# A change to a kernel

A Trainium2 kernel in raw Bass for eight cores. Each change is traced through the code before it is run; then its result is given, and at the end why.

## The inputs

From the reference program:

~~~python
kernel_name = 'mk_sandwich_d1_jaxref_r8_49f40a'
~~~

The reference program's inputs, by name, type and shape, before any split over the cores:

~~~text
L0_attn_x: float32 [8, 512, 128]
L0_attn_w_qkv: float32 [128, 6144]
L0_attn_w_out: float32 [1024, 128]
L0_ffn_router_W: float32 [128, 15]
L0_ffn_router_b: float32 [15]
L0_ffn_sW1: float32 [128, 128]
L0_ffn_sb1: float32 [128]
L0_ffn_sW2: float32 [128, 128]
L0_ffn_sb2: float32 [128]
L0_ffn_eW1: float32 [15, 128, 128]
L0_ffn_eb1: float32 [15, 128]
L0_ffn_eW2: float32 [15, 128, 128]
L0_ffn_eb2: float32 [15, 128]
~~~

## The kernel

This version passes the check below. Parts that the changes do not touch are left out, as marked.

~~~python
from contextlib import ExitStack
import concourse.bass as bass
from concourse import mybir
CORES = 8
P = 128
S, D = 512, 128
H = 8
NT = S // P
E = 15
EA = E + 1
EP = 16
TOPK = 3
SCALE = float(D) ** -0.5
EPS = 1e-5
MASKED = -1e30
BIG = 3e38
# ... lines 17 to 19 left out
HALVES = [(0, NT // 2), (NT // 2, NT)]
# ... lines 21 to 24 left out
UNITS = [full(0), full(1)] + [half_of_two(n, h, h + 1) for n in range(2) for h in range(2, H, 2)]
NU = len(UNITS)
HALF_DONE = [max(u for u in range(NU) if any(lo <= t < hi for _, t in UNITS[u])) for lo, hi in HALVES]
LAST = NU - 1
assert HALF_DONE == [NU - 4, LAST]
def runs_of(u):
    heads = [h for h, _ in UNITS[u]]
    return [(h, heads.index(h), heads.index(h) + heads.count(h)) for h in sorted(set(heads))]
def first_slots(u):
    return [c for c, (_, t) in enumerate(UNITS[u]) if t == 0]
# ... lines 35 to 38 left out
def groups_of(u):
    groups = []
    for c in rows_of(u):
        if groups and UNITS[u][c][1] == 0:
            groups[-1].append(c)
        else:
            groups.append([c])
    return groups
def p_place(u, c, j):
    t, first = UNITS[u][c][1], UNITS[u][0][1]
    if len(runs_of(u)) == 1:
        return (NT - 1) * j + t
    return (NT - 1) * (c // 2) + j + t if first == 0 else 2 * NT * (c // 2) + 2 * j + t - first
P_TILES = 4 * NT
GROUP0 = [sum(len(groups_of(w)) for w in range(u)) for u in range(NU + 1)]
def attends_of(u):
    last = groups_of(u)[-1]
    every = [(run, j) for run in runs_of(u) for j in range(UNITS[u][run[2] - 1][1] + 1)]
# ... lines 57 to 65 stand in the diff
    after_expert = {0: [("x1_normalise", 1)], 3: [("x1_turned", 1)], 7: [("logits", 1)],
                    9: [("exp_gates", 1), ("gates", 1)], 10: [("top_gates", 1)], 12: [("add_shared", 0)],
                    13: [("gates_turned", 1)], 14: [("gate_bias", 1)]}
    steps = [("att_moved", 1, 0)]
    for e in range(EARLY_HIDDEN, E):
        steps.append(("hidden", 0, e))
# ... lines 72 to 91 stand in the diff
                   [("hidden", 0, 2), ("hidden", 0, 3), ("exp_gates", 0, 0), ("gates", 0, 0)],
# ... lines 93 to 101 stand in the diff
    return slice(t * P, (t + 1 if to is None else to) * P)
def castle_moe(nc, x, w_qkv, w_out, router_w, router_b, s_w1, s_b1, s_w2, s_b2, e_w1, e_b1, e_w2, e_b2, out):
    ALU, ACT, AX = mybir.AluOpType, mybir.ActivationFunctionType, mybir.AxisListType
    ctx = ExitStack()
    with ctx:
        def sb(name, shape, dt=F32):
            return ctx.enter_context(nc.sbuf_tensor(name, shape, dt))
        vu = sb("vu", [P, NT, H * D])
        hidden = vu[:, :, :].rearrange("p t n -> p (t n)").rearrange("p (e n) -> p e n", e=EA)
        vp_hi, vp_lo = sb("vp_hi", [P, NT - 1, H * D], F32R), sb("vp_lo", [P, NT - 1, H * D], F32R)
        MID_TILE, LAST_TILE = (hi - 1 for _, hi in HALVES)
        vp_whole = {MID_TILE: sb("vp_mid", [P, H * D]), LAST_TILE: sb("vp_last", [P, H * D])}
# ... lines 114 to 122 left out
        w_raw = dict(vu=work[:, 5 * 1024:6 * 1024], qu=work[:, 6 * 1024:7 * 1024],
                     **{n: vu[:, t, :] for t, n in enumerate(["ku", "q", "k", "v"])})
# ... lines 125 to 142 left out
        ffn, result, normed, x1, shared, weighed = (late[:, n * S:(n + 1) * S].rearrange("p (t n) -> p t n", t=NT) for n in range(6))
# ... lines 144 to 148 left out
        w2 = sb("w2", [P, EA, D])
# ... lines 150 to 152 left out
        rb = sb("rb", [P, E])
# ... lines 154 to 162 left out
        stats, mv = sb("stats", [P, NT, 6]), sb("mv", [P, NT, 2])
        var_eps, rstd, half_power = sb("var_eps", [P, NT]), sb("rstd", [P, NT]), sb("half_power", [P, NT])
        y_t, y_hi, y_lo = xn_t, qu_hi, qu_lo
        top, route_sum, route_inv = sb("top", [P, NT]), sb("route_sum", [P, NT]), sb("route_inv", [P, NT])
        N_MAX = 8
        logits, gates = sb("logits", [P, NT, E]), sb("gates", [P, NT, E + N_MAX - TOPK])
        top8, chosen, others = sb("top8", [P, NT, N_MAX]), sb("chosen", [P, NT, N_MAX]), sb("others", [P, NT, E + N_MAX - TOPK])
        cw, cw_t = sb("cw", [P, NT, EA]), sb("cw_t", [EA, S])
        bank = [ctx.enter_context(nc.psum_tensor(f"bank{n}", [P, 512], F32)) for n in range(8)]
        b_att, b_q, b_u, b_la = bank[0], bank[1], bank[2], bank[3]
        b_rows, b_pt = bank[4:6], bank[6:8]
        N_VALUES = 16
        VALUE_BANK = [0, 1, 0, 1, 5, 4, 7, 5, 7, 0, 4, 5, 1, 7, 6, 0]
        VALUES_V = [1, 3] + list(range(8, 15))
# ... lines 177 to 184 stand in the diff
            wt_made wt_moved_a wt_moved_v prod_made prod_hi prod_lo wu_hi_made wu_lo_made w1_hi_made w1_lo_made
            mid_made silu_zeroed b1_made b1_moved
            xn_ready xt_made xhi_made xlo_made xt_whole val_made val_hi val_moved_a val_moved_v
            q_made u_made qhi_made qlo_made u_moved uhi_made quku_made tanh_la la_made su_made tanh_made silu_made silu_masked
# ... lines 189 to 195 stand in the diff
                at = p_place(u, slots[-1], 0) * P
                yield dst[:, at:at + 2 * P], src[:, 0:2 * P]
                return
            at = 0
            for c in sorted(slots):
                tiles, place = UNITS[u][c][1] + 1, p_place(u, c, 0)
                n = min(tiles, NT - 1)
                step = p_place(u, c, 1) - place
                first = min(place, P_TILES - step * n)
                blocks = dst[:, first * P:(first + step * n) * P].rearrange("p (j q) -> p j q", j=n)
                yield (blocks[:, :, (place - first) * P:(place - first + 1) * P],
                       src[:, at:at + n * P].rearrange("p (j q) -> p j q", j=n))
# ... lines 208 to 220 left out
        def p_bank(u, g):
            return (b_pt[0], b_pt[1], b_q, b_pt[0] if u == LAST else b_u)[g]
        block = ctx.enter_context(nc.Block())
        xv = x.rearrange("(t p) d -> p t d", p=P)
        ov = out.rearrange("(t p) d -> p t d", p=P)
# ... lines 226 to 232 left out
        def _(sp):
            sp.dma_start(x_in[:, :, :], xv).then_inc(s["x_loaded"], 16)
            for n in order[0:2] + ["vu"] + order[2:]:
                sp.dma_start(w_raw[n], w_qkv[:, QKVS[n] * 1024:(QKVS[n] + 1) * 1024]).then_inc(s["w_" + n], 16)
            sp.dma_start(wo_raw[:, :, :], w_out.rearrange("(h p) n -> p h n", p=P)).then_inc(s["wo_loaded"], 16)
            sp.dma_start(w1_raw[:, 0:E, :], e_w1.rearrange("e d n -> d e n")).then_inc(s["ffn_loaded"], 16)
            sp.dma_start(w1_raw[:, E, :], s_w1).then_inc(s["ffn_loaded"], 16)
            sp.dma_start(w2[:, 0:E, :], e_w2.rearrange("e d n -> d e n")).then_inc(s["ffn_loaded"], 16)
            sp.dma_start(w2[:, E, :], s_w2).then_inc(s["ffn_loaded"], 16)
            sp.dma_start(b1_raw[0:E, :], e_b1).then_inc(s["ffn_loaded"], 16)
            sp.dma_start(b1_raw[E:EA, :], s_b1.rearrange("(a n) -> a n", a=1)).then_inc(s["ffn_loaded"], 16)
            sp.dma_start(b2[0:E, :], e_b2).then_inc(s["ffn_loaded"], 16)
# ... lines 245 to 254 stand in the diff
            g.memset(ident[:, :], 0.0).then_inc(s["consts_made"], 1)
            g.memset(quarter[:, :, :], 0.25).then_inc(s["consts_made"], 1)
            g.memset(chosen[:, :, TOPK:N_MAX], -1.0).then_inc(s["consts_made"], 1)
            g.memset(gates[:, :, E:], -1.0).then_inc(s["consts_made"], 1)
            g.memset(rw[:, E:EP], 0.0).then_inc(s["consts_made"], 1)
            g.memset(cw[:, :, E:EA], 1.0).then_inc(s["consts_made"], 1)
            g.memset(half_power[:, :], -0.5).then_inc(s["consts_made"], 1)
            pool.wait_ge(s["consts_made"], 7)
            g.affine_select(out=ident[:, :], in_=ident[:, :], compare_op=ALU.not_equal, fill=1.0, base=0,
                            pattern=[[-1, P]], channel_multiplier=1).then_inc(s["consts_made"], 1)
            g.affine_select(out=quarter[:, :, :], in_=quarter[:, :, :], compare_op=ALU.is_gt, fill=0.0, base=0,
                            pattern=[[0, NT], [-1, P]], channel_multiplier=1).then_inc(s["consts_made"], 1)
            norms = [0]
            def inverse_root(lo, hi):
                norms[0] += 1
                pool.wait_ge(s["var_made"], norms[0])
                g.tensor_tensor(rstd[:, lo:hi], var_eps[:, lo:hi], half_power[:, lo:hi], ALU.pow).then_inc(s["rstd_made"], 1)
# ... lines 272 to 275 left out
            def unit(u):
                for n, c in enumerate(rows_of(u)):
                    if u == LAST - 1 and n == 1:
                        inverse_root(*HALVES[0])
                    pool.wait_ge(s["inv_made"], NT * u + n + 1)
                    g.tensor_scalar(probs(u, c), probs(u, c), row_inv[:, c:c + 1], 1.0,
                                    ALU.mult, ALU.mult).then_inc(s["row_normed"], 1)
                if u + 1 < NU:
                    mask_silu(u + 1)
                if u == LAST - 1:
                    inverse_root(*HALVES[0])
            def join_values(half):
                c = slice(half * 512, half * 512 + 512)
                pool.wait_ge(s["val_moved_v"], VALUES_V.index(8 + 2 * MID_TILE + half) + 1)
                g.tensor_tensor(vp_whole[MID_TILE][:, c], vp_hi[:, MID_TILE, c].bitcast(F32), vp_lo[:, MID_TILE, c].bitcast(F32), ALU.add)\
                    .then_inc(s["mid_made"], 1)
            def join_turned(n):
                t = tile(*HALVES[n])
                pool.wait_ge(s["ylo_made"], n + 1)
                g.tensor_tensor(y_t[:, t], y_hi[:, t].bitcast(F32), y_lo[:, t].bitcast(F32), ALU.add).then_inc(s["y_joined"], 1)
            def split_w1(part):
                pool.wait_ge(s["w1_hi_made"], part + 1)
                e = slice(part * EA // W1_PARTS, (part + 1) * EA // W1_PARTS)
                g.tensor_tensor(w1_lo[:, e, :], w1_raw[:, e, :], w1_hi[:, e, :].bitcast(F32), ALU.subtract)\
                    .then_inc(s["w1_lo_made"], 1)
            def add_shared(n, e):
                lo, hi = HALVES[n]
                k = SHARED_ORDER.index((n, e))
                pool.wait_ge(s["bias_moved"], n + 1)
                pool.wait_ge(s["ye_weighed"], HALF_TILES * (k + 1))
                if k:
# ... lines 307 to 320 stand in the diff
            pool.wait_ge(s["prod_made"], 2 * len(products))
            g.memset(silu_zeros, 0.0).then_inc(s["silu_zeroed"], 1)
            mask_silu(0)
            for u in range(NU):
                unit(u)
                if u < 2:
                    join_values(u)
                elif u < 2 + W1_PARTS:
                    split_w1(u - 2)
                if u == LAST:
                    join_turned(0)
            for stage, n, e in FFN_STEPS:
                if stage in ("att_stats", "x1_stats", "finish"):
                    inverse_root(*HALVES[n])
# ... lines 335 to 343 stand in the diff
            def mm3(dst, a_hi, a_lo, c_hi, c_lo, start=True, stop=True, skip=False):
                mm(dst, a_lo, c_hi, start=start, stop=False, skip_group_check=skip)
                mm(dst, a_hi, c_lo, start=False, stop=False, skip_group_check=skip)
                return mm(dst, a_hi, c_hi, start=False, stop=stop, skip_group_check=skip)
            def value_group(k):
                before = [n for n in range(k) if VALUE_BANK[n] == VALUE_BANK[k]]
                if before:
                    wait_values(before[-1])
                elif VALUE_BANK[k] == VALUE_BANK[1]:
                    pe.wait_ge(s["xlo_made"], 1)
                if k == 12:
# ... lines 355 to 362 left out
            def wait_values(k):
                if k in VALUES_V:
                    pe.wait_ge(s["val_moved_v"], VALUES_V.index(k) + 1)
                else:
                    pe.wait_ge(s["val_moved_a"], VALUES_A.index(k) + 1)
            def project(dst, hi_part, lo_part, u, made):
# ... lines 369 to 371 left out
                last.then_inc(s[made], 1)
            def project_u(u):
                project(b_u, mu_hi, mu_lo, u, "u_made")
            def project_q(u):
                project(b_q, mq_hi, mq_lo, u, "q_made")
            def lookahead_logits(u):
# ... lines 378 to 380 left out
                if len(runs_of(u)) == 1:
                    for c, (_, t) in enumerate(UNITS[u]):
                        last = mm(b_la[:, tile(c)], xn_t[:, tile(t)], qu_t[:, tile(c)], start=True, stop=True)
                else:
                    for c in range(HALF_TILES):
# ... lines 386 to 388 left out
            def lookahead_sum(u):
                pe.wait_ge(s["la_made"], u + 1)
                for c, (h, t) in enumerate(UNITS[u]):
                    last = mm(b_la[:, tile(c)], la_t[:, c, :], vu[:, t, h * D:(h + 1) * D], start=True, stop=True)
                last.then_inc(s["su_made"], 1)
            def score_row(u, n):
# ... lines 395 to 398 left out
                if c in first_slots(u):
                    last = mm(row_place(u, n), q_first[:, first_slots(u).index(c), :], xn_t[:, 0:w], start=True, stop=True)
# ... lines 401 to 403 left out
            def transpose_rows(u, g):
                slots = groups_of(u)[g]
                pe.wait_ge(s["row_normed"], NT * u + rows_of(u).index(slots[-1]) + 1)
# ... lines 407 to 410 left out
                elif g == 3:
# ... lines 412 to 418 left out
            def attend(u, products):
                early, late = attends_of(u) if products else ([], [])
                for (h, a, b), j in products:
# ... lines 422 to 424 left out
                    done = ((h, a, b), j) == late[-1] and u in HALF_DONE
                    if j == UNITS[u][b - 1][1]:
                        if j == MID_TILE:
                            pe.wait_ge(s["mid_made"], 2)
                        last = mm(b_att[:, tile(j)], vp_whole[j][:, c], p_last[u % 2][:, b // HALF_TILES - 1, :],
                                  start=False, stop=done, skip_group_check=True)
                    else:
                        last = mm3(b_att[:, tile(t, t + b - c0)], vp_hi[:, j, c], vp_lo[:, j, c],
                                   p_hi[u % 2][:, at:at + (b - c0) * P], p_lo[u % 2][:, at:at + (b - c0) * P],
                                   start=u == 0 and ((h, a, b), j) == (early + late)[0], stop=done, skip=True)
                    if done:
# ... lines 436 to 501 left out
            def router_logits(n):
                lo, hi = HALVES[n]
                pe.wait_ge(s["y_joined"], n + 1)
                for t in range(lo, hi):
                    last = mm(b_tail[n][:, t * EP:(t + 1) * EP], y_t[:, tile(t)], rw[:, :], start=True, stop=True)
                last.then_inc(s["logits_made"], 1)
            def gates_turned(n):
                lo, hi = HALVES[n]
                pe.wait_ge(s["cw_ready"], n + 1)
                for t in range(lo, hi):
                    last = nc.tensor.transpose(b_tail[n][0:EA, tile(t)], cw[:, t, :], ident[:, :])
                last.then_inc(s["cwt_made"], 1)
            def gate_bias(n):
                lo, hi = HALVES[n]
                pe.wait_ge(s["cwt_moved"], n + 1)
                pe.wait_ge(s["hid_ready"], HIDDEN_ORDER.index((n, E)) + 1)
                for t in range(lo, hi):
                    mm(b_tail[n][:, tile(t)], cw_t[:, tile(t)], b2[:, :], start=True, stop=False)
                    last = mm(b_tail[n][:, tile(t)], hidden[:, E, tile(t - lo)], w2[:, E, :], start=False, stop=True)
                last.then_inc(s["bias_made"], 1)
            def hidden_layer(n, e):
                lo, hi = HALVES[n]
                k, w = HIDDEN_ORDER.index((n, e)), (hi - lo) * P
                if e == E:
                    pe.wait_ge(s["ylo_made"], n + 1)
                    pe.wait_ge(s["w1_lo_made"], W1_PARTS)
                if 0 < k < len(HID_BANK):
                    pe.wait_ge(s["row_maxed"], NT * NU - len(HID_BANK) + k + 1)
                if k >= len(HID_BANK):
# ... lines 531 to 549 stand in the diff
                elif stage == "x1_turned":
                    x1_turned(n)
                elif stage == "logits":
                    router_logits(n)
                elif stage == "gates_turned":
                    gates_turned(n)
                elif stage == "gate_bias":
                    gate_bias(n)
# ... lines 558 to 564 stand in the diff
                if k >= 4:
                    pe.wait_ge(s["wt_moved_a" if k % 2 == 0 else "wt_moved_v"], (k - 4) // 2 + 1)
                for n in range(4):
                    c = (half * 4 + n) * D
                    last = nc.tensor.transpose(bank[4 + k % 4][:, tile(n)], w_raw[order[m]][:, c:c + D], ident[:, :])
                last.then_inc(s["wt_made"], 1)
            def multiply_weights(k):
                _, left, right = products[k // 2]
                half = k % 2
                pe.wait_ge(s["wt_moved_v" if half else "wt_moved_a"], (left if right is None else right) + 1)
                if right is None:
                    pe.wait_ge(s["wo_loaded"], 16)
                if k >= 2:
                    pe.wait_ge(s["prod_lo"], k - 1)
                for n in range(4):
                    h = half * 4 + n
                    rhs = wo_raw[:, h, :] if right is None else w_t[:, right, h * D:(h + 1) * D]
                    last = mm(bank[PRODUCT_BANK[k]][:, tile(n)], w_t[:, left, h * D:(h + 1) * D], rhs, start=True, stop=True)
                last.then_inc(s["prod_made"], 1)
            pe.wait_ge(s["zeros_made"], 1)
            for _ in range(WARM_UP):
                mm(b_att[:, 0:P], p_last[0][:, 0, :], p_last[0][:, 0, :], start=True, stop=True)
# ... lines 587 to 590 left out
            for t in range(NT):
                last = nc.tensor.transpose(b_q[:, tile(t)], xn[:, t, :], ident[:, :])
# ... lines 593 to 636 left out
            for todo in FFN_STEPS:
                ffn_step(*todo)
        @block.scalar
        def _(act):
            a = nc.scalar.activation
            def move_values(k):
# ... lines 643 to 645 left out
                if k < 8:
                    a(vu[:, t, c], value_bank(k)[:, :], ACT.Copy).then_inc(s["val_moved_a"], 1)
                elif k < 14:
                    a(vp_hi[:, t, c], value_bank(k)[:, :], ACT.Copy).then_inc(s["val_hi"], 1)
                else:
                    a(vp_whole[LAST_TILE][:, c], value_bank(k)[:, :], ACT.Copy).then_inc(s["val_moved_a"], 1)
            def move_u(u):
                act.wait_ge(s["u_made"], u + 1)
                if len(runs_of(u)) == 1:
                    a(qu_t[:, :], b_u[:, :], ACT.Copy).then_inc(s["u_moved"], 1)
                else:
                    a(qu_hi[:, :], b_u[:, :], ACT.Copy).then_inc(s["uhi_made"], 1)
            def q_high(u):
                act.wait_ge(s["q_made"], u + 1)
                heads, split = split_queries(u)
                if split < S // heads:
                    a(q_first[:, 0:heads, :], by_head(b_q, heads)[:, :, 0:P], ACT.Copy)
                a(by_head(q_hi, heads)[:, :, S // heads - split:], by_head(b_q, heads)[:, :, S // heads - split:], ACT.Copy)\
                    .then_inc(s["qhi_made"], 1)
            def tanh_logits(u):
                act.wait_ge(s["quku_made"], u + 1)
                a(b_la[:, :], b_la[:, :], ACT.Tanh, scale=0.5).then_inc(s["tanh_la"], 1)
            def tanh_sums(u):
                act.wait_ge(s["su_made"], u + 1)
                a(tanh_su[:, :, :], b_la[:, :].rearrange("p (t q) -> p t q", q=P), ACT.Tanh, scale=-1.0)\
                    .then_inc(s["tanh_made"], 1)
            def exp_row(u, n):
                c = rows_of(u)[n]
                act.wait_ge(s["row_maxed"], NT * u + n + 1)
                a(probs(u, c), probs(u, c), ACT.Exp, bias=neg_max[:, c:c + 1], scale=-1.0,
                  accum_out=row_sum[:, c:c + 1]).then_inc(s["row_exped"], 1)
            def p_high(u, g):
                act.wait_ge(s["pt_made"], GROUP0[u] + g + 1)
                tiles = sum(UNITS[u][c][1] + 1 for c in groups_of(u)[g])
                for c in groups_of(u)[g]:
                    if UNITS[u][c][1] == UNITS[u][-1][1]:
                        a(p_last[u % 2][:, (c + 1) // HALF_TILES - 1, :], p_bank(u, g)[:, tile(tiles - 1)], ACT.Copy)
                for dst, src in p_blocks(p_hi[u % 2], p_bank(u, g), u, groups_of(u)[g]):
                    last = a(dst, src, ACT.Copy)
                last.then_inc(s["pt_hi"], 1)
            def att_moved(n):
                t = tile(*HALVES[n])
                act.wait_ge(s["att_made"], n + 1)
                a(att_t[:, t], b_att[:, t], ACT.Copy).then_inc(s["att_moved"], 1)
            def y_high(n):
                t = tile(*HALVES[n])
                act.wait_ge(s["yt_made"], n + 1)
                a(y_hi[:, t], b_tail[n][:, t], ACT.Copy).then_inc(s["yhi_made"], 1)
# ... lines 694 to 716 left out
            def w1_high(part):
                e = slice(part * EA // W1_PARTS, (part + 1) * EA // W1_PARTS)
                act.wait_ge(s["ffn_loaded"], 16 * 9)
                a(w1_hi[:, e, :], w1_raw[:, e, :], ACT.Copy).then_inc(s["w1_hi_made"], 1)
            def exp_gates(n):
                lo, hi = HALVES[n]
                act.wait_ge(s["logits_shifted"], n + 1)
                a(gates[:, lo:hi, 0:E], logits[:, lo:hi, :], ACT.Exp).then_inc(s["gates_exped"], 1)
            def move_gates(n):
                t = tile(*HALVES[n])
                act.wait_ge(s["cwt_made"], n + 1)
                a(cw_t[:, t], b_tail[n][0:EA, t], ACT.Copy).then_inc(s["cwt_moved"], 1)
            def relu(n, e):
                lo, hi = HALVES[n]
# ... lines 731 to 746 stand in the diff
                a(shared[:, lo:hi, :], b_tail[n][:, tile(lo, hi)].rearrange("p (t n) -> p t n", n=D), ACT.Copy).then_inc(s["bias_moved"], 1)
            def ffn_step(stage, n, e):
                if stage == "att_moved":
                    att_moved(n)
                elif stage == "x1_turned":
                    y_high(n)
                elif stage == "exp_gates":
                    exp_gates(n)
                elif stage == "gates_turned":
                    move_gates(n)
                elif stage == "hidden":
# ... lines 758 to 765 stand in the diff
            def product_high(k):
                act.wait_ge(s["prod_made"], k + 1)
                hi = prod_dst[products[k // 2][0]][0]
                a(hi[:, (k % 2) * 512:(k % 2) * 512 + 512], bank[PRODUCT_BANK[k]][:, :], ACT.Copy,
                  scale=1.0 if k >= 4 else SCALE).then_inc(s["prod_hi"], 1)
            move_weights(0)
            move_weights(2)
            act.wait_ge(s["xt_made"], 1)
            a(xn_hi[:, :], b_q[:, :], ACT.Copy).then_inc(s["xhi_made"], 1)
            act.wait_ge(s["w_vu"], 16)
            a(wu_hi[:, :], w_raw["vu"], ACT.Copy).then_inc(s["wu_hi_made"], 1)
# ... lines 777 to 800 left out
            a(b1[:, :], b_pt[0][:, 0:EA], ACT.Copy).then_inc(s["b1_moved"], 1)
# ... lines 802 to 804 left out
            for todo in LAST_UNIT_STEPS[-1] + FFN_STEPS:
                ffn_step(*todo)
        @block.vector
        def _(dve):
            v = nc.vector
            norms, summed, steps = [0], [0], [0]
            def row_sums(tiles, lo, hi, wait_tile=None):
                norms[0] += 1
                for t in range(lo, hi):
                    if wait_tile:
                        wait_tile(t)
                    v.bn_stats(stats[:, t, :], tiles(t)).then_inc(s["stats_made"], 1)
                    summed[0] += 1
            def row_variances(lo, hi):
                for t in range(lo, hi):
                    dve.wait_ge(s["stats_made"], summed[0] - hi + t + 1)
                    last = v.bn_aggr(mv[:, t, :], stats[:, t, :])
                last.then_inc(s["mv_made"], 1)
                dve.wait_ge(s["mv_made"], norms[0])
                v.tensor_scalar(var_eps[:, lo:hi], mv[:, lo:hi, 1], EPS, None, ALU.add).then_inc(s["var_made"], 1)
            def row_stats(tiles, lo, hi):
                row_sums(tiles, lo, hi)
                row_variances(lo, hi)
            def normalise(dst, tiles, lo, hi):
                dve.wait_ge(s["rstd_made"], norms[0])
                for t in range(lo, hi):
                    last = v.tensor_scalar(dst[:, t, :], tiles(t), mv[:, t, 0:1], rstd[:, t:t + 1], ALU.subtract, ALU.mult)
# ... lines 832 to 834 left out
            def att_tile(t):
                return b_tokens[t // HALF_TILES][:, tile(t)]
            def x1_tile(t):
                return x1[:, t, :]
            def ffn_tile(t):
                return ffn[:, t, :]
            def low_part(dst, src, hi):
                return v.tensor_tensor(dst, src, hi.bitcast(F32), ALU.subtract)
# ... lines 843 to 851 left out
            def p_low(u, g):
                dve.wait_ge(s["pt_hi"], GROUP0[u] + g + 1)
                slots = groups_of(u)[g]
                for (dst, src), (hi, _) in zip(p_blocks(p_lo[u % 2], p_bank(u, g), u, slots), p_blocks(p_hi[u % 2], p_bank(u, g), u, slots)):
                    last = low_part(dst, src, hi)
                last.then_inc(s["pt_moved"], 1)
            def q_low(u):
                dve.wait_ge(s["qhi_made"], u + 1)
                heads, split = split_queries(u)
                low_part(*(by_head(q, heads)[:, :, S // heads - split:] for q in (q_lo, b_q, q_hi))).then_inc(s["qlo_made"], 1)
            def u_low(u):
                if len(runs_of(u)) == 2:
                    dve.wait_ge(s["uhi_made"], sum(len(runs_of(w)) == 2 for w in range(u + 1)))
                    low_part(qu_lo[:, :], b_u[:, :], qu_hi[:, :]).then_inc(s["u_moved"], 1)
            def lookahead(u):
                dve.wait_ge(s["tanh_la"], u + 1)
                v.scalar_tensor_tensor(la_t[:, :, :], b_la[:, :].rearrange("p (t q) -> p t q", q=P), 1.0,
                                       quarter[:, :, :], ALU.add, ALU.mult).then_inc(s["la_made"], 1)
            def silu(u):
                dve.wait_ge(s["tanh_made"], u + 1)
                v.scalar_tensor_tensor(diag[u % 2], tanh_su[:, :, :], 1.0, b_la[:, :].rearrange("p (t q) -> p t q", q=P),
                                       ALU.subtract, ALU.mult).then_inc(s["silu_made"], 1)
            def max_row(u, n):
# ... lines 875 to 877 left out
                v.tensor_tensor_reduce(out=probs(u, c), in0=row_place(u, n), in1=neg_silu[u % 2][:, c, S - w:S],
                                       scale=-1.0, scalar=BIG, op0=ALU.add, op1=ALU.min,
# ... lines 880 to 887 left out
            def att_normalise(n):
                lo, hi = HALVES[n]
                normalise(normed, att_tile, lo, hi).then_inc(s["att_normed"], 1)
                dve.wait_ge(s["att_normed"], n + 1)
                v.tensor_tensor(x1[:, lo:hi, :], normed[:, lo:hi, :], x_in[:, lo:hi, :], ALU.add).then_inc(s["x1_ready"], 1)
            def x1_sums(n):
                dve.wait_ge(s["x1_ready"], n + 1)
                row_sums(x1_tile, *HALVES[n])
            def x1_stats(n):
                x1_sums(n)
                row_variances(*HALVES[n])
# ... lines 899 to 904 left out
            def unit(u):
# ... lines 906 to 908 left out
                if u == LAST:
                    row_variances(*HALVES[0])
# ... lines 911 to 958 left out
            def step(ins):
                ins.then_inc(s["route_step"], 1)
                steps[0] += 1
            def wait_step():
                dve.wait_ge(s["route_step"], steps[0])
            def shift_logits(n):
                lo, hi = HALVES[n]
                wide = [P, hi - lo, E]
                dve.wait_ge(s["logits_made"], n + 1)
                dve.wait_ge(s["rb_loaded"], 16)
                raw = b_tail[n][:, lo * EP:hi * EP].rearrange("p (t e) -> p t e", e=EP)[:, :, 0:E]
                step(v.tensor_tensor(logits[:, lo:hi, :], raw, rb[:, :].unsqueeze(1).to_broadcast(wide), ALU.add))
# ... lines 971 to 973 left out
                v.tensor_tensor(logits[:, lo:hi, :], logits[:, lo:hi, :], top[:, lo:hi].unsqueeze(2).to_broadcast(wide),
                                ALU.subtract).then_inc(s["logits_shifted"], 1)
            def softmax_gates(n):
                lo, hi = HALVES[n]
                dve.wait_ge(s["gates_exped"], n + 1)
                step(v.tensor_reduce(route_sum[:, lo:hi], gates[:, lo:hi, 0:E], AX.X, ALU.add))
# ... lines 980 to 982 left out
                step(v.tensor_tensor(gates[:, lo:hi, 0:E], gates[:, lo:hi, 0:E], route_inv[:, lo:hi].unsqueeze(2).to_broadcast([P, hi - lo, E]), ALU.mult))
            def top_gates(n):
                lo, hi = HALVES[n]
                wait_step()
                for t in range(lo, hi):
                    last = v.max(top8[:, t, :], gates[:, t, 0:E])
                step(last)
                wait_step()
                step(v.tensor_copy(chosen[:, lo:hi, 0:TOPK], top8[:, lo:hi, 0:TOPK]))
                wait_step()
                for t in range(lo, hi):
                    last = v.match_replace(others[:, t, :], chosen[:, t, :], gates[:, t, :], 0.0)
# ... lines 995 to 1040 stand in the diff
                elif stage == "gates":
                    softmax_gates(n)
                elif stage == "top_gates":
                    top_gates(n)
                elif stage == "att_stats":
                    att_stats(n)
                elif stage == "att_normalise":
                    att_normalise(n)
                elif stage == "x1_stats":
                    x1_stats(n)
                elif stage == "x1_normalise":
# ... lines 1052 to 1060 stand in the diff
                    finish(n)
            def move_weights(k):
                dve.wait_ge(s["wt_made"], k + 1)
                v.tensor_copy(w_t[:, k // 2, 512:1024], bank[4 + k % 4][:, :]).then_inc(s["wt_moved_v"], 1)
            def product_low(k):
                dve.wait_ge(s["prod_hi"], k + 1)
                hi, lo = prod_dst[products[k // 2][0]]
                c = slice((k % 2) * 512, (k % 2) * 512 + 512)
                v.scalar_tensor_tensor(lo[:, c], bank[PRODUCT_BANK[k]][:, :], 1.0 if k >= 4 else SCALE,
                                       hi[:, c].bitcast(F32), ALU.mult, ALU.subtract).then_inc(s["prod_lo"], 1)
            v.memset(p_last[0][:, 0, :], 0.0).then_inc(s["zeros_made"], 1)
            dve.wait_ge(s["x_loaded"], 16)
# ... lines 1073 to 1077 left out
            low_part(xn_lo[:, :], b_q[:, :], xn_hi[:, :]).then_inc(s["xlo_made"], 1)
# ... lines 1079 to 1103 left out
            for todo in sum(LAST_UNIT_STEPS[len(groups_of(LAST)) - 1:], []) + FFN_STEPS:
                ffn_step(*todo)
INS = ["x", "w_qkv", "w_out", "router_W", "router_b", "sW1", "sb1", "sW2", "sb2", "eW1", "eb1", "eW2", "eb2"]
def kernel(**inputs):
# ... lines 1108 to 1112 left out
    for n in INS:
        a = np.ascontiguousarray(inputs[("L0_attn_" if n in INS[:3] else "L0_ffn_") + n])
        arrays[f"in_{n}"] = a
        args.append(nc.dram_tensor(f"in_{n}", a.shape[1:] if n == "x" else a.shape, F32, kind="ExternalInput").ap())
    args.append(nc.dram_tensor("out", (S, D), F32, kind="ExternalOutput").ap())
# ... lines 1118 to 1121 left out
~~~

## The check

Each version is built for the chip and then run in the instruction-level simulator with its race detector on. The run must end, and the outputs must be finite and agree with the reference within bounds. A version can fail by a data race, a semaphore race, a deadlock, NaN or inf, wrong values, a read of memory that it has not written, or a refusal by the build. The simulator fills memory that was never written with NaN and refuses most reads of bytes that still belong to an earlier tile. The race detector takes semaphore waits and drains, with what follows from them, as order. Queue order serves between TensorE's matmuls and transposes, except in the row-tile case below; on another engine it does not order a compute instruction's write after an earlier compute instruction's read, whatever the distance. It also counts as data races, when nothing orders them, two engines on one PSUM bank and 32-partition quadrant, reads included; two matmuls from different row tiles of one tiling mode into one bank and quadrant; and two Pool instructions in which different Q7 cores both read or both write the same 16 partitions, the cores being counted from each operand's start partition. A wait on an engine's compute instruction covers its earlier compute instructions. Most reads of SBUF or PSUM bytes last written under another tensor's name are refused, padding included.

## Change 1, to the kernel above

~~~diff
--- before.py
+++ after.py
@@ -57,9 +57,11 @@
     late = [(run, j) for run, j in every if any(run[1] <= c < run[2] and UNITS[u][c][1] >= j for c in last)]
     return [a for a in every if a not in late], late
 HID_LAG = 8
-ADD_SHARED = 13
+ADD_SHARED = 11
 MAKE_RESULT = 0
-SHARED = [(0, 1, 4, 7, 10), (1, 4, 7, 10)]
+HID_SLOTS = [1, 2, 3, 5, 6, 8, 9, 10, 11]
+BY_TILE = 3
+SHARED = [(0, 1, 4, 7, 10), (1, 4, 6, 8)]
 def ffn_steps():
     after_hidden = {6: [("top_gates", 0)], 7: [("att_tokens", 1)], 8: [("att_stats", 1)], 9: [("att_normalise", 1)],
                     10: [("x1_stats", 1)], 11: [("gates_turned", 0)], 13: [("gate_bias", 0)]}
@@ -72,20 +74,25 @@
         steps += [(stage, n, 0) for stage, n in after_hidden.get(e, [])]
     hidden = [("hidden", 1, e) for e in [E, *range(E)]]
     for e in range(E):
-        steps.append(("expert", 0, e))
+        steps += [("expert", 0, (e, t)) for t in range(*HALVES[0])]
         steps += [(stage, n, 0) for stage, n in after_expert.get(e, [])]
         if e >= HID_LAG:
             steps.append(hidden.pop(0))
     steps.append(("finish", 0, 0))
-    for e in range(E):
-        if hidden:
+    for e in range(E - BY_TILE):
+        if e in HID_SLOTS:
             steps.append(hidden.pop(0))
-        steps.append(("expert", 1, e))
+        steps += [("expert", 1, (e, t)) for t in range(*HALVES[1])]
         if e == MAKE_RESULT:
             steps.append(("result", 0, 0))
         if e == ADD_SHARED:
             steps.append(("add_shared", 1, 0))
-    return steps + [("finish", 1, 0)]
+    assert not hidden
+    first, last = range(*HALVES[1])
+    steps += [("expert", 1, (e, first)) for e in range(E - BY_TILE, E)]
+    steps += [("expert", 1, (E - BY_TILE, last)), ("tile_stats", 1, first)]
+    steps += [("expert", 1, (e, last)) for e in range(E - BY_TILE + 1, E)]
+    return steps + [("tile_stats", 1, last), ("tile_result", 1, first), ("tile_result", 1, last)]
 EARLY_HIDDEN = 6
 LAST_UNIT_STEPS = [[], [],
                    [("hidden", 0, E), ("hidden", 0, 0), ("hidden", 0, 1), ("logits", 0, 0)],
@@ -93,9 +100,12 @@
                    [("hidden", 0, 4), ("hidden", 0, 5)]]
 FFN_STEPS = ffn_steps()
 HIDDEN_ORDER = [(n, e) for stage, n, e in sum(LAST_UNIT_STEPS, []) + FFN_STEPS if stage == "hidden"]
-EXPERT_ORDER = [(n, e) for stage, n, e in FFN_STEPS if stage == "expert"]
+YE_ORDER = [(n, *which) for stage, n, which in FFN_STEPS if stage == "expert"]
+SHARED_TILES = [(n, e, t) for n, e, t in YE_ORDER if e in SHARED[n]]
+OWN_TILES = [(n, e, t) for n, e, t in YE_ORDER if e not in SHARED[n]]
+EXPERT_ORDER = [(n, e) for n, e, t in YE_ORDER if t == HALVES[n][0]]
 SHARED_ORDER = [(n, e) for n, e in EXPERT_ORDER if e in SHARED[n]]
-OWN_ORDER = [(n, e) for n, e in EXPERT_ORDER if e not in SHARED[n]]
+TAIL = [(n, e, t) for n, e, t in YE_ORDER if n and e >= E - BY_TILE]
 HALF_TILES = NT // 2
 W1_PARTS = 4
 def tile(t, to=None):
@@ -177,8 +187,15 @@
         VALUES_A = [0, 2, 4, 5, 6, 7, 15]
         HID_BANK = [b_la, *b_rows]
         YE_BANK = [*b_pt, b_att]
+        TAIL_BANK = [b_u, b_q, *HID_BANK, YE_BANK[EXPERT_ORDER.index((1, E - BY_TILE)) % len(YE_BANK)]]
         b_tokens = [b_pt[1], b_q]
         b_tail = [b_u, b_q]
+        def output_bank(n, e, t):
+            if (n, e, t) in TAIL:
+                return TAIL_BANK[TAIL.index((n, e, t))]
+            return YE_BANK[EXPERT_ORDER.index((n, e)) % len(YE_BANK)]
+        def outputs_made(n, e, t):
+            return YE_ORDER.index((n, e, t if (n, e, t) in TAIL else HALVES[n][1] - 1)) + 1
         def value_bank(k):
             return bank[VALUE_BANK[k]]
         names = """zeros_made x_loaded wo_loaded ffn_loaded rb_loaded consts_made stored
@@ -189,7 +206,7 @@
             row_made row_maxed row_exped inv_made row_normed pt_made pt_hi pt_moved att_made att_moved atok_made
             stats_made mv_made var_made rstd_made att_normed x1_ready x1n_ready yt_made yhi_made ylo_made y_joined
             logits_made logits_shifted gates_exped route_step cw_ready
-            cwt_made cwt_moved bias_made bias_moved hid_made hid_ready ye_made ye_added ye_weighed shared_added shared_joined ffn_normed ffn_centred result_ready""".split()
+            cwt_made cwt_moved bias_made bias_moved hid_made hid_ready ye_made ye_added ye_weighed shared_added shared_joined ffn_normed ffn_centred result_ready first_ready last_ready""".split()
         s = {n: ctx.enter_context(nc.semaphore(n)) for n in names + ["w_" + n for n in QKVS]}
         def p_blocks(dst, src, u, slots):
             if len(slots) == 2 and len(runs_of(u)) == 2:
@@ -245,10 +262,13 @@
             sp.dma_start(b2[E:EA, :], s_b2.rearrange("(a n) -> a n", a=1)).then_inc(s["ffn_loaded"], 16)
             sp.dma_start(rw[:, 0:E], router_w).then_inc(s["ffn_loaded"], 16)
             sp.dma_start(rb[:, :], router_b.partition_broadcast(P)).then_inc(s["rb_loaded"], 16)
-            for n, (lo, hi) in enumerate(HALVES):
-                sp.wait_ge(s["result_ready"], n + 1)
-                sp.dma_start(ov[:, lo:hi, :], result[:, lo:hi, :]).then_inc(s["stored"], 16)
-            sp.wait_ge(s["stored"], 16 * len(HALVES))
+            lo, hi = HALVES[0]
+            sp.wait_ge(s["result_ready"], 1)
+            sp.dma_start(ov[:, lo:hi, :], result[:, lo:hi, :]).then_inc(s["stored"], 16)
+            for t, ready in zip(range(*HALVES[1]), ("first_ready", "last_ready")):
+                sp.wait_ge(s[ready], 1)
+                sp.dma_start(ov[:, t, :], result[:, t, :]).then_inc(s["stored"], 16)
+            sp.wait_ge(s["stored"], 16 * 3)
         @block.gpsimd
         def _(pool):
             g = nc.gpsimd
@@ -307,14 +327,15 @@
                     pool.wait_ge(s["shared_added"], k)
                 w = weighed[:, HALF_TILES * (k % 2):HALF_TILES * (k % 2 + 1), :]
                 g.tensor_tensor(shared[:, lo:hi, :], shared[:, lo:hi, :], w, ALU.add).then_inc(s["shared_added"], 1)
-            def make_result(n):
-                lo, hi = HALVES[n]
-                pool.wait_ge(s["rstd_made"], norms[0])
+            made = [0]
+            def make_result(lo, hi, rooted, ready):
+                pool.wait_ge(s["rstd_made"], rooted)
                 for t in range(lo, hi):
                     last = g.tensor_scalar(normed[:, t, :], ffn[:, t, :], mv[:, t, 0:1], rstd[:, t:t + 1], ALU.subtract, ALU.mult)
                 last.then_inc(s["ffn_normed"], 1)
-                pool.wait_ge(s["ffn_normed"], 1)
-                g.tensor_tensor(result[:, lo:hi, :], normed[:, lo:hi, :], x1[:, lo:hi, :], ALU.add).then_inc(s["result_ready"], 1)
+                made[0] += 1
+                pool.wait_ge(s["ffn_normed"], made[0])
+                g.tensor_tensor(result[:, lo:hi, :], normed[:, lo:hi, :], x1[:, lo:hi, :], ALU.add).then_inc(s[ready], 1)
             inverse_root(0, NT)
             pool.wait_ge(s["xlo_made"], 1)
             g.tensor_tensor(xn_t[:, :], xn_hi[:, :].bitcast(F32), xn_lo[:, :].bitcast(F32), ALU.add).then_inc(s["xt_whole"], 1)
@@ -335,9 +356,13 @@
                 elif stage == "x1_turned":
                     join_turned(n)
                 elif stage == "result":
-                    make_result(n)
-                elif stage == "expert" and e in SHARED[n]:
-                    add_shared(n, e)
+                    make_result(*HALVES[0], norms[0], "result_ready")
+                elif stage == "tile_stats":
+                    inverse_root(e, e + 1)
+                elif stage == "tile_result" and e == HALVES[1][0]:
+                    make_result(e, e + 1, norms[0] - 1, "first_ready")
+                elif stage == "expert" and e[0] in SHARED[n] and e[1] == HALVES[n][1] - 1:
+                    add_shared(n, e[0])
         @block.tensor
         def _(pe):
             mm = nc.tensor.matmul
@@ -531,19 +556,23 @@
                     pe.wait_ge(s["hid_ready"], k - len(HID_BANK) + 1)
                 mm3(HID_BANK[k % len(HID_BANK)][:, 0:w], w1_hi[:, e, :], w1_lo[:, e, :], y_hi[:, tile(lo, hi)], y_lo[:, tile(lo, hi)])\
                     .then_inc(s["hid_made"], 1)
-            def output_layer(n, e):
-                lo, hi = HALVES[n]
-                k = EXPERT_ORDER.index((n, e))
-                pe.wait_ge(s["hid_ready"], HIDDEN_ORDER.index((n, e)) + 1)
-                if k >= len(YE_BANK):
-                    before = EXPERT_ORDER[k - len(YE_BANK)]
-                    if before in SHARED_ORDER:
-                        pe.wait_ge(s["ye_weighed"], HALF_TILES * (SHARED_ORDER.index(before) + 1))
+            def output_tile(n, e, t):
+                lo, hi = HALVES[n]
+                if t == lo:
+                    pe.wait_ge(s["hid_ready"], HIDDEN_ORDER.index((n, e)) + 1)
+                users = [which for which in YE_ORDER[:YE_ORDER.index((n, e, t))]
+                         if which[:2] != (n, e) and output_bank(*which) is output_bank(n, e, t)]
+                if users and (t == lo or (n, e, t) in TAIL):
+                    if users[-1] in SHARED_TILES:
+                        pe.wait_ge(s["ye_weighed"], SHARED_TILES.index(users[-1]) + 1)
                     else:
-                        pe.wait_ge(s["ye_added"], HALF_TILES * (OWN_ORDER.index(before) + 1))
-                for t in range(hi - lo):
-                    last = mm(YE_BANK[k % len(YE_BANK)][:, tile(t)], hidden[:, e, tile(t)], w2[:, e, :], start=True, stop=True)
-                last.then_inc(s["ye_made"], 1)
+                        pe.wait_ge(s["ye_added"], OWN_TILES.index(users[-1]) + 1)
+                if (n, e, t) == TAIL[0]:
+                    pe.wait_ge(s["bias_moved"], len(HALVES))
+                if (n, e, t) == TAIL[2]:
+                    pe.wait_ge(s["hid_ready"], len(HIDDEN_ORDER))
+                mm(output_bank(n, e, t)[:, tile(t - lo)], hidden[:, e, tile(t - lo)], w2[:, e, :], start=True, stop=True)\
+                    .then_inc(s["ye_made"], 1)
             def ffn_step(stage, n, e):
                 if stage == "att_tokens":
                     att_tokens(n)
@@ -558,7 +587,7 @@
                 elif stage == "hidden":
                     hidden_layer(n, e)
                 elif stage == "expert":
-                    output_layer(n, e)
+                    output_tile(n, *e)
             def turn_weights(k):
                 m, half = k // 2, k % 2
                 pe.wait_ge(s["w_" + order[m]], 16)
@@ -731,16 +760,16 @@
                 k, w = HIDDEN_ORDER.index((n, e)), (hi - lo) * P
                 act.wait_ge(s["hid_made"], k + 1)
                 a(hidden[:, e, 0:w], HID_BANK[k % len(HID_BANK)][:, 0:w], ACT.Relu, bias=b1[:, e:e + 1]).then_inc(s["hid_ready"], 1)
-            def weigh_expert(n, e):
-                lo, hi = HALVES[n]
-                k, ye = SHARED_ORDER.index((n, e)), EXPERT_ORDER.index((n, e))
-                act.wait_ge(s["ye_made"], ye + 1)
-                act.wait_ge(s["cw_ready"], n + 1)
-                if k >= 2:
-                    act.wait_ge(s["shared_added"], k - 1)
-                for t in range(lo, hi):
-                    a(weighed[:, HALF_TILES * (k % 2) + t - lo, :], YE_BANK[ye % len(YE_BANK)][:, tile(t - lo)], ACT.Copy,
-                      scale=cw[:, t, e:e + 1]).then_inc(s["ye_weighed"], 1)
+            def weigh_tile(n, e, t):
+                lo, hi = HALVES[n]
+                k = SHARED_ORDER.index((n, e))
+                if t == lo:
+                    act.wait_ge(s["ye_made"], outputs_made(n, e, t))
+                    act.wait_ge(s["cw_ready"], n + 1)
+                    if k >= 2:
+                        act.wait_ge(s["shared_added"], k - 1)
+                a(weighed[:, HALF_TILES * (k % 2) + t - lo, :], output_bank(n, e, t)[:, tile(t - lo)], ACT.Copy,
+                  scale=cw[:, t, e:e + 1]).then_inc(s["ye_weighed"], 1)
             def move_bias(n):
                 lo, hi = HALVES[n]
                 act.wait_ge(s["bias_made"], n + 1)
@@ -758,8 +787,8 @@
                     relu(n, e)
                 elif stage == "gate_bias":
                     move_bias(n)
-                elif stage == "expert" and e in SHARED[n]:
-                    weigh_expert(n, e)
+                elif stage == "expert" and e[0] in SHARED[n]:
+                    weigh_tile(n, *e)
             def move_weights(k):
                 act.wait_ge(s["wt_made"], k + 1)
                 a(w_t[:, k // 2, 0:512], bank[4 + k % 4][:, :], ACT.Copy).then_inc(s["wt_moved_a"], 1)
@@ -995,46 +1024,40 @@
                 step(last)
                 wait_step()
                 v.tensor_tensor(cw[:, lo:hi, 0:E], gates[:, lo:hi, 0:E], others[:, lo:hi, 0:E], ALU.subtract).then_inc(s["cw_ready"], 1)
-            def add_expert(n, e):
-                lo, hi = HALVES[n]
-                k, ye = OWN_ORDER.index((n, e)), EXPERT_ORDER.index((n, e))
-                first = k == 0 or OWN_ORDER[k - 1][0] != n
-                if first:
+            def add_tile(n, e, t):
+                made, weight = output_bank(n, e, t)[:, tile(t - HALVES[n][0])], cw[:, t, e:e + 1]
+                if t not in written:
                     dve.wait_ge(s["cw_ready"], n + 1)
-                dve.wait_ge(s["ye_made"], ye + 1)
-                for t in range(lo, hi):
-                    made, weight = YE_BANK[ye % len(YE_BANK)][:, tile(t - lo)], cw[:, t, e:e + 1]
-                    if first:
-                        last = v.tensor_scalar(ffn[:, t, :], made, weight, None, ALU.mult)
-                    else:
-                        if joined and joined[-1] == (n, done[0]):
-                            dve.wait_ge(s["shared_joined"], t + 1)
-                        else:
-                            wait_added(n, t)
-                        last = v.scalar_tensor_tensor(ffn[:, t, :], made, weight, ffn[:, t, :], ALU.mult, ALU.add)
-                    last.then_inc(s["ye_added"], 1)
-            def wait_added(n, t):
-                dve.wait_ge(s["ye_added"], HALF_TILES * (done[0] - 1) + t - HALVES[n][0] + 1)
+                dve.wait_ge(s["ye_made"], outputs_made(n, e, t))
+                if t not in written:
+                    last = v.tensor_scalar(ffn[:, t, :], made, weight, None, ALU.mult)
+                else:
+                    wait_added(t)
+                    last = v.scalar_tensor_tensor(ffn[:, t, :], made, weight, ffn[:, t, :], ALU.mult, ALU.add)
+                last.then_inc(s["ye_added"], 1)
+                written[t] = ("ye_added", OWN_TILES.index((n, e, t)) + 1)
+            def wait_added(t):
+                dve.wait_ge(s[written[t][0]], written[t][1])
             def add_shared(n):
                 dve.wait_ge(s["shared_added"], sum(len(experts) for experts in SHARED[:n + 1]))
                 for t in range(*HALVES[n]):
-                    wait_added(n, t)
+                    wait_added(t)
                     v.tensor_tensor(ffn[:, t, :], shared[:, t, :], ffn[:, t, :], ALU.add).then_inc(s["shared_joined"], 1)
-                joined.append((n, done[0]))
+                    written[t] = ("shared_joined", t + 1)
             def finish(n):
                 lo, hi = HALVES[n]
-                row_sums(ffn_tile, lo, hi, lambda t: wait_added(n, t))
+                row_sums(ffn_tile, lo, hi, wait_added)
                 row_variances(lo, hi)
-                if n:
-                    for t in range(lo, hi):
-                        last = v.tensor_scalar(normed[:, t, :], ffn[:, t, :], mv[:, t, 0:1], None, ALU.subtract)
-                    last.then_inc(s["ffn_centred"], 1)
-                    dve.wait_ge(s["ffn_centred"], 1)
-                    dve.wait_ge(s["rstd_made"], norms[0])
-                    for t in range(lo, hi):
-                        last = v.scalar_tensor_tensor(result[:, t, :], normed[:, t, :], rstd[:, t:t + 1], x1[:, t, :], ALU.mult, ALU.add)
-                    last.then_inc(s["result_ready"], 1)
-            joined, done = [], [0]
+            def tile_stats(t):
+                row_sums(ffn_tile, t, t + 1, wait_added)
+                row_variances(t, t + 1)
+            def tile_result(t):
+                v.tensor_scalar(normed[:, t, :], ffn[:, t, :], mv[:, t, 0:1], None, ALU.subtract).then_inc(s["ffn_centred"], 1)
+                dve.wait_ge(s["ffn_centred"], 1)
+                dve.wait_ge(s["rstd_made"], norms[0])
+                v.scalar_tensor_tensor(result[:, t, :], normed[:, t, :], rstd[:, t:t + 1], x1[:, t, :], ALU.mult, ALU.add)\
+                    .then_inc(s["last_ready"], 1)
+            written = {}
             def ffn_step(stage, n, e):
                 if stage == "logits":
                     shift_logits(n)
@@ -1052,9 +1075,12 @@
                     x1_normalise(n)
                 elif stage == "x1_turned":
                     y_low(n)
-                elif stage == "expert" and e not in SHARED[n]:
-                    add_expert(n, e)
-                    done[0] += 1
+                elif stage == "expert" and e[0] not in SHARED[n]:
+                    add_tile(n, *e)
+                elif stage == "tile_stats":
+                    tile_stats(e)
+                elif stage == "tile_result" and e == HALVES[1][1] - 1:
+                    tile_result(e)
                 elif stage == "add_shared":
                     add_shared(n)
                 elif stage == "finish":
~~~

### Trace

1. Hunks in order.
   - Constants: `ADD_SHARED` 13→11, new `HID_SLOTS` and `BY_TILE`, and `SHARED[1]` = (1,4,6,8).
   - `ffn_steps`: expert steps become per tile, hidden slots are explicit, and the last three half-1 experts run tile by tile with `tile_stats` and `tile_result`.
   - Orders: `YE_ORDER`, `SHARED_TILES`, `OWN_TILES` and `TAIL` replace `OWN_ORDER`.
   - Banks: `TAIL_BANK`, `output_bank`, `outputs_made`. Names: `first_ready`, `last_ready`.
   - SP: three stores, wait on 48.
   - Pool: `make_result(lo, hi, rooted, ready)`, per-tile roots, shared add on the last tile only.
   - PE: `output_tile`. ACT: `weigh_tile`. DVE: `add_tile`, `written`, `tile_stats`, `tile_result`.

2. Schedule. `hidden` has 16 half-1 entries: E, then 0..14. In half 0, `e >= HID_LAG` pops at 8..14, which is seven (E, 0..5). Nine remain (6..14) for nine slots, 1,2,3,5,6,8,9,10,11, all below `E - BY_TILE` = 12. `assert not hidden` holds. Hidden 6 comes before expert 1, hidden 10 before expert 6, 11 before 8, and 14 before 11. Each expert therefore follows its hidden layer in PE order, so no circular wait arises here. Can relu(1,e) overwrite `hidden[:, e]` while half-0 expert e reads it? Hidden (1,E) and 0..5 are issued at half-0 experts 8..14, after experts 0..5 and after `gate_bias(0)`; the later ones come after the half. Relu waits on `hid_made`, which covers those earlier PE reads.

3. Orders. `YE_ORDER` has 60 entries and `EXPERT_ORDER` 30, with (1,12) at 27. `TAIL` = (12,2),(13,2),(14,2),(12,3),(13,3),(14,3), all half 1. YE banks are `[bank6, bank7, bank0]`, and 27 % 3 = 0 gives bank6. `TAIL_BANK` is therefore banks 2,1,3,4,5,6: six distinct banks for six tiles.

4. PE waits outside the tail. For (0,3,0), `users[-1]` is (0,0,1), a shared tile, index 1, so the wait is `ye_weighed` >= 2: both tiles read. For (0,5,0), the bank's last user is (0,2,1), the second own tile, so `ye_added` >= 2. Middle trip (1,9,2), index 24, bank6: the last user is (1,6,3), shared, and its weigh count is awaited. (1,11), index 26, bank0, waits for (1,8,3). The second tile takes no wait, but the first tile's wait covers the whole bank. Experts 0..2 have no users, matching the removed `if k >= len(YE_BANK)`.

5. Can a reader touch a bank while PE writes its second tile? `outputs_made` outside the tail gives the index of tile `HALVES[n][1] - 1` plus one: 2 for (0,0,0), 4 for (0,1,0). `weigh_tile` waits on it at `t == lo`, and `add_tile` on every tile. Both matmuls are done before either read; the Trainium skill's PSUM page makes same bank and quadrant the unit of collision, and that unit is guarded.

6. Tail banks. Banks 2 and 1 last served `b_tail`. `if (n, e, t) == TAIL[0]: pe.wait_ge(s["bias_moved"], len(HALVES))` needs 2, which ACT's `move_bias(1)` gives after step `("gate_bias", 1)` behind half-0 expert 14. DVE's logit reads precede `cw_ready`, on which `gates_turned` already made PE wait. Banks 3,4,5: TAIL[2] waits `hid_ready` >= 32. Half 0 has E,0..5 early plus 6..14, 16 layers, and half 1 has 16, so 32 is exactly the last relu, and it covers all earlier ones. Bank6 for (14,3): the filter `which[:2] != (n, e)` leaves (1,9,3) last; 9 is not shared, so the `ye_added` wait orders it. Each tail bank has one writer and then DVE, which waits for that tile's own index. TAIL[3] reads `hidden` 12, whose readiness was awaited at (12,2) on the same queue.

7. Does the `is` comparison hold? `b_pt`, `b_rows`, `b_att`, `b_u` and `b_q` are elements of `bank`, so identity survives slicing.

8. ACT and Pool shared path. `ye_weighed` rises two per expert, and Pool waits `HALF_TILES * (k + 1)`: 2 at k=0, 18 at k=8. Slot k % 2 is reused after `shared_added` >= k-1, which is expert k-2's add. Pool acts only when `e[1] == HALVES[n][1] - 1`; every half-1 shared expert is below 12, so this occurs once each. DVE `add_shared(1)` waits 5+4 = 9, and expert 8 is issued before step 11. Its ACT and Pool producers do not depend on that DVE step.

9. DVE accumulation. The first own tiles are (0,2,0),(0,2,1), then (1,0,2),(1,0,3); each waits `cw_ready` and multiplies. Later trips wait on the stored pair; (0,3,0) waits `ye_added` >= 1. After the join, `written[t] = ("shared_joined", t + 1)`: values 1,2,3,4 in issue order, correct. (1,12,2) waits `shared_joined` 3. The read-after-write hazard that the Trainium skill's VectorE page describes for back-to-back ops is closed by these waits.

10. Statistics. `tile_stats(2)` comes after (1,12,3); by then `written[2]` is (1,14,2), that tile's last add. For one tile `summed[0] - hi + t + 1` reduces to `summed[0]`. `mv_made` rises once per call, as does `norms`. Pool runs `inverse_root(2,3)` then `(3,4)`, the DVE order. Let N be the final norm count; tile 2 waits `rstd_made` >= `norms[0] - 1` = N-1, its own root, and DVE tile 3 waits N. Column 3 of `var_eps` may be written while Pool reads column 2: disjoint bytes. `rstd[:, 2]` is rewritten after `var_made`, which covers DVE's earlier reads.

11. New Pool accesses: `normed`, `ffn`, `x1`, `result`, `mv` and `rstd` column 2. All are SBUF, legal for Pool. `ffn` and `x1` were written by DVE before the `var_made` count that precedes `rstd_made` N-1. Earlier `normed` use in `att_normalise(1)` ends at `x1_ready`, well before that. Is `ffn_normed` still discriminating? `made` gives 1 for half 0 and 2 for tile 2, so yes. The x1 normalisation body is left out, so its destination is not guessed; DVE has since waited for `logits_made`, behind the turned tokens.

12. Final result. `ffn_centred` is raised only once, so 1 is right. `first_ready` comes only from Pool and `last_ready` only from DVE; each is awaited before its store. Three stores give 48. They share `stored`, but the only wait is for the full sum. The old `finish(1)` waits reappear in `tile_stats` and `tile_result`.

13. Step tuples. `e[0]` is evaluated only when `stage == "expert"`; `tile_stats` carries an integer. PE and ACT ignore the new stages. Pool's queue places the root of tile 3 before the result of tile 2, which delays work but awaits only DVE, and DVE's `tile_stats(3)` needs nothing from that result.

14. Weighing: counts, banks and columns all agree, and no circular wait appears. The riskiest new access is the tail matmul into banks 2,1,3,4,5; `bias_moved` >= 2 and `hid_ready` >= 32 close it. The forecast is a pass, with the remaining doubt in omitted lines.

Verdict before the run: it passes the check (chance of passing: 88 in 100).

### Result

The version passed the check. It also gave the right result on a Trainium2 chip.

## Why change 1 passed

A near version failed with a data race:

~~~text
PsumBankConflict: PSUM bank conflict (core 0): Activation READ(bank6) and the earlier PE WRITE(bank6) both use PSUM bank 6, partitions 0-31, and nothing orders them: the earlier instruction is PE instruction #614 and engine Activation is only synchronized with PE instructions through #613.
Prior Instruction I-1060 :  PE Matmult out=[dt.float32@bank6_set+128:[[512, 128], [1, 128]]] in=[dt.float32@w2_set:[[2048, 128], [1, 128]], dt.float32@vu_set+128:[[4096, 128], [1, 128]]] start_tensor_calc=True stop_tensor_calc=True tile_size=(128, 128) tile_position=(0, 0)  update:S[ye_made]++1
[cut]
~~~

From that version to this one (the hunks that bear on the fault; 3 others are left out):

~~~diff
--- before.py
+++ after.py
@@ -187,6 +188,13 @@
         HID_BANK = [b_la, *b_rows]
         YE_BANK = [*b_pt, b_att]
+        TAIL_BANK = [b_u, b_q, *HID_BANK, YE_BANK[EXPERT_ORDER.index((1, E - BY_TILE)) % len(YE_BANK)]]
         b_tokens = [b_pt[1], b_q]
         b_tail = [b_u, b_q]
+        def output_bank(n, e, t):
+            if (n, e, t) in TAIL:
+                return TAIL_BANK[TAIL.index((n, e, t))]
+            return YE_BANK[EXPERT_ORDER.index((n, e)) % len(YE_BANK)]
+        def outputs_made(n, e, t):
+            return YE_ORDER.index((n, e, t if (n, e, t) in TAIL else HALVES[n][1] - 1)) + 1
         def value_bank(k):
             return bank[VALUE_BANK[k]]
@@ -751,11 +763,11 @@
             def weigh_tile(n, e, t):
                 lo, hi = HALVES[n]
-                k, bank_of = SHARED_ORDER.index((n, e)), EXPERT_ORDER.index((n, e)) % len(YE_BANK)
-                act.wait_ge(s["ye_made"], YE_ORDER.index((n, e, t)) + 1)
+                k = SHARED_ORDER.index((n, e))
                 if t == lo:
+                    act.wait_ge(s["ye_made"], outputs_made(n, e, t))
                     act.wait_ge(s["cw_ready"], n + 1)
                     if k >= 2:
                         act.wait_ge(s["shared_added"], k - 1)
-                a(weighed[:, HALF_TILES * (k % 2) + t - lo, :], YE_BANK[bank_of][:, tile(t - lo)], ACT.Copy,
+                a(weighed[:, HALF_TILES * (k % 2) + t - lo, :], output_bank(n, e, t)[:, tile(t - lo)], ACT.Copy,
                   scale=cw[:, t, e:e + 1]).then_inc(s["ye_weighed"], 1)
             def move_bias(n):
@@ -1014,9 +1026,8 @@
                 v.tensor_tensor(cw[:, lo:hi, 0:E], gates[:, lo:hi, 0:E], others[:, lo:hi, 0:E], ALU.subtract).then_inc(s["cw_ready"], 1)
             def add_tile(n, e, t):
-                k, bank_of = OWN_TILES.index((n, e, t)), EXPERT_ORDER.index((n, e)) % len(YE_BANK)
-                made, weight = YE_BANK[bank_of][:, tile(t - HALVES[n][0])], cw[:, t, e:e + 1]
+                made, weight = output_bank(n, e, t)[:, tile(t - HALVES[n][0])], cw[:, t, e:e + 1]
                 if t not in written:
                     dve.wait_ge(s["cw_ready"], n + 1)
-                dve.wait_ge(s["ye_made"], YE_ORDER.index((n, e, t)) + 1)
+                dve.wait_ge(s["ye_made"], outputs_made(n, e, t))
                 if t not in written:
                     last = v.tensor_scalar(ffn[:, t, :], made, weight, None, ALU.mult)
~~~

The easiest place to break is the reading of the first tile. Outside the tail, both token tiles of one expert share one bank, and PE now raises `ye_made` once per tile. The near version let `weigh_tile` go on `YE_ORDER.index((n, e, t)) + 1`, which is 1 for (0, 0, 0). ACT could then read columns 0 to 127 of bank 6 while PE wrote columns 128 to 255.

The message fits: its write is at `bank6_set+128`, with `w2_set` at offset 0 and `vu_set+128`, so expert 0, second tile. The message names ACT as the reader; its instruction is cut off, but the per-tile wait makes it the read of the first tile. ACT was synchronized only through #613, and the write is #614.

This version takes `outputs_made`, which outside the tail uses `HALVES[n][1] - 1`. The wait is 2 for (0, 0, 0), so both matmuls are complete before either read. `add_tile` had the same per-tile wait and gets the same cure; whether its reads would also have been reported was not run. In the tail the six tiles lie in banks 2, 1, 3, 4, 5 and 6, so a per-tile count is enough there.

The deciding rule, in the message and on the Trainium skill's PSUM page, is that two engines on one bank and quadrant need an order even at disjoint columns. The original kernel was protected by one `ye_made` increment, on the last matmul of each expert.

The trace in hindsight. The forecast was right. Step 5 decided it: it asked whether a reader can touch the bank during the second matmul and closed this with the counts 2 and 4, which recount correctly. That is the near version's fault. Step 14 ranked the tail matmuls as riskiest instead; step 6 gives their waits, and the 32 hidden layers, six banks and the tail's last users recount. Step 11 left the x1 normalisation body open because its lines are not printed; the clean run shows no race or wrong value there in the simulator.

To carry over. When a semaphore that counted a whole PSUM bank's matmuls is changed to count each tile, check that every reader still waits for the last matmul into that bank, or that each tile has its own bank.
